# A change to a kernel

A Trainium2 kernel in raw Bass. Each change is traced through the code before it is run; then its result is given, and at the end why.

## The inputs

From the reference program:

~~~python
kernel_name = 'mk_adaln_ffn_d2_seqx_r4_59dd1c'
~~~

The reference program's inputs, by name, type and shape:

~~~text
x: float32 [8, 256, 512]
itok_Bx257_0_4111: int32 [8, 257]
itok_B_37_3939: int32 [8]
itok_B_0_6: int32 [8]
L0_cond_Wq: float32 [512, 512]
L0_cond_Wk: float32 [256, 512]
L0_cond_Wv: float32 [256, 512]
L0_cond_Wo: float32 [512, 512]
L0_cond_q_norm_scale: float32 [64]
L0_cond_k_norm_scale: float32 [64]
L0_cond_k_blocks: float32 [4112, 4, 16, 64]
L0_cond_v_blocks: float32 [4112, 4, 16, 64]
L0_ffn_gate_w: float32 [8, 512]
L0_ffn_W: float32 [512, 512]
L0_ffn_atoms: float32 [64, 4096]
L0_ffn_expert_atom_weights: float32 [8, 64]
L0_ffn_importance: float32 [8, 4096]
L0_ffn_mask_idx: int32 [4096]
L1_cond_W: float32 [512, 512]
L1_cond_A: float32 [8, 16, 512]
L1_cond_Bm: float32 [8, 512, 16]
L1_cond_scalings: float32 [8]
L1_ffn_gate_w: float32 [512, 8]
L1_ffn_fc1_w: float32 [8, 512, 512]
L1_ffn_fc1_b: float32 [8, 512]
L1_ffn_fc2_w: float32 [8, 512, 512]
L1_ffn_fc2_b: float32 [8, 512]
L1_ffn_alpha: float32 [8]
~~~

## The kernel

This version passes the check below. Parts that the changes do not touch are left out, as marked.

~~~python
import numpy as np
import concourse.bass as bass
from concourse import mybir
from contextlib import ExitStack
F32 = mybir.dt.float32
BF16 = mybir.dt.bfloat16
I32 = mybir.dt.int32
ALU = mybir.AluOpType
ACT = mybir.ActivationFunctionType
AX = mybir.AxisListType.X
P = 128
NB, T, D = 8, 256, 512
N = NB * T
NT = N // P
KC = D // P
NH, NG, HD = 8, 4, 64
BLK, NBLK = 16, 257
NPHYS = 16 * NBLK
SEQ = BLK * NBLK
WIN = 256
NJ = 2 * WIN
NC = NJ // P
KW = WIN + P
# ... lines 24 to 28 left out
NE = 8
# ... lines 30 to 34 left out
MW = 3
RANK = 16
BIG = 1e30
NQK = NH + NG
QK = NQK * HD
HEADS = (0, 2, 1, 3, 4, 6, 5, 7)
def words(region, off, dims, dt=F32, parts=P):
# ... lines 42 to 46 left out
        return a
# ... lines 48 to 54 stand in the diff
            return ctx.enter_context(nc.sbuf_tensor(name, shape, dt))
# ... lines 56 to 100 left out
        mask = words(R2, 8960, [2, KW])
        key_bias = words(R2, 9728, [2, KW])
# ... lines 103 to 109 left out
        a_rows = words(R3, 0, [NT, D])
# ... lines 111 to 116 left out
        fc1 = words(R2, 0, [KC, NE, D])
        fc2 = words(R1, 0, [KC, NE, D])
        b1_bc = words(R4, 0, [NE, D])
# ... lines 120 to 125 left out
        w1_t = words(R3, 5376, [KC, D])
        lora_a = words(R3, 7424, [KC, P])
        lora_b = sb("lora_b", [P, D])
        x2_rows = words(R4, 0, [NT, D])
# ... lines 130 to 133 left out
        band = sb("band", [P, KW], BF16)
        jrow = sb("jrow", [P, NJ], BF16)
        gate0 = sb("gate0", [P, KC, NE])
        gate1 = sb("gate1", [P, KC, NE])
        wo_g = sb("wo_g", [P, KC, NE])
        w1_g = sb("w1_g", [P, KC, NE])
        b_g = sb("b_g", [P, NE])
        lens_i = sb("lens_i", [P, NB], I32)
# ... lines 142 to 147 stand in the diff
        alpha_bc = sb("alpha_bc", [P, NE])
# ... lines 149 to 194 left out
        meta = sb("meta", [P, 2, NT, MW])
# ... lines 196 to 206 left out
        slot_i = sb("slot_i", [P, 2, NT], I32)
# ... lines 208 to 213 left out
        ps = ctx.enter_context(nc.psum_tensor("ps", [P, 8, 512], F32))
# ... lines 215 to 223 left out
        S = {}
# ... lines 225 to 231 stand in the diff
                     "l_in l_tx l_xt l_mm l_ye l_st k_in k_tx k_xt k_m1 k_hb k_hg k_th k_ht k_m2 k_ye k_yb k_st "
                     "c_in c_x1 c_tx c_xt c_xa c_xe c_h c_x2 c_g c_lg c_st").split():
            S2[name] = sem2(name)
        S4 = {name: [sem(f"{name}_{i}") for i in range(4)] for name in ("x_in", "qkv", "a1", "p1p")}
# ... lines 236 to 250 stand in the diff
                    out[x] = (bk, base[bk] + n[bk])
                    n[bk] += 1
            return out
        def periods(eng, period):
            period(0, "first", 0, 0)
            with eng.Fori(0, NB // 2 - 1) as i:
                period(2 * i + 1, "mid", 1, i)
# ... lines 258 to 261 left out
        def _(sp):
            for dst, src in (
# ... lines 264 to 267 left out
                sp.dma_start(dst, src).then_inc(S["rope_d"], 16)
            for dst, src in (
# ... lines 270 to 275 left out
                sp.dma_start(dst, src).then_inc(S["p0_dma"], 16)
            sp.wait_ge(S["w_qkv"], 16)
            for dst, src in (
# ... lines 279 to 281 left out
                sp.dma_start(dst, src).then_inc(S["sparse_d"], 16)
            chunked = "(k p) n -> p k n"
# ... lines 284 to 300 left out
            def zero_rows(b):
                sp.dma_start(xz[:, b], zero[:, 0:2 * D].unsqueeze(1).broadcast_to([P, NE, 2 * D])).then_inc(S["zrows"], 16)
# ... lines 303 to 313 left out
            sp.dma_start(w_o, d["wo_t"].rearrange(chunked, p=P)).then_inc(S["att_w"], 16)
# ... lines 315 to 320 stand in the diff
            sp.dma_start(q_in, qb_v[:, 1, :, :]).then_inc(S["q_ld"], 16)
            zero_rows(1)
            whole = "(p a) n -> p (a n)"
            sp.dma_start(d["acc0"].rearrange(whole, p=P), d["x"].rearrange(whole, p=P)).then_inc(S["acc_z"], 16)
# ... lines 325 to 337 stand in the diff
                    sp.dma_start(meta_in[:, s, :], meta_d[bass.ds(row, P), :]).then_inc(meta_load, 16)
                def rows_of(t):
                    return [sp.value_load(row_i[0:1, bass.ds(t + s, 1)], min_val=0, max_val=ROWS - P) for s in range(2)]
# ... lines 341 to 346 stand in the diff
                with sp.Fori(0, NTILE // 2 - 1) as i:
                    rows = rows_of(2 * i + 2)
                    for s in range(2):
                        sp.wait_ge(read[s], i + 1)
                        fetch(rows[s], s)
                    sp.wait_ge(meta_read, i + 1)
# ... lines 353 to 369 stand in the diff
            out_v = d["out"].rearrange("(t p) n -> p t n", p=P)
# ... lines 371 to 373 left out
            for s in range(2):
# ... lines 375 to 401 stand in the diff
                pass
        @block.gpsimd
        def _(po):
            po.iota(iot[:, 0:32], [[1, 32]], base=0, channel_multiplier=0)
            po.iota(iot[:, 32:33], [[0, 1]], base=0, channel_multiplier=1)
            po.iota(tile_ii[:], [[1, NTILE]], base=0, channel_multiplier=0)
# ... lines 408 to 420 left out
            po.memset(band[:], 0.0)
            po.drain()
            po.affine_select(out=tri[:], in_=tri[:], compare_op=ALU.is_gt, fill=0.0, base=0,
# ... lines 424 to 433 stand in the diff
            po.tensor_tensor(eq_low, eq_all, low[:].unsqueeze(1).broadcast_to([P, ST, P]), ALU.mult).then_inc(S["eql"], 1)
            def old_rows(b):
                for c in range(2):
                    col = c * NB + b
                    po.indirect_dma_start(out=kv[b % 2][:, c, :], out_offset=None, in_=d["kv_pool"],
                                          in_offset=bass.IndirectOffsetOnAxis(ap=old_idx[:, col:col + 1], axis=0)
                                          ).then_inc(S2["kvc"][b % 2], 16)
            def new_rows(b):
                for c in (2, 3):
                    col = c * NB + b
                    po.indirect_dma_start(out=kv[b % 2][:, c, :], out_offset=None, in_=d["new_kv"],
                                          in_offset=bass.IndirectOffsetOnAxis(ap=new_idx[:, col:col + 1], axis=0)
                                          ).then_inc(S2["kvd"][b % 2], 16)
                po.wait_ge(S2["kvc"][b % 2], 32 * (b // 2 + 1))
                for c in range(2):
                    col = c * NB + b
# ... lines 450 to 467 stand in the diff
                po.wait_ge(S2["p1w"][s], 32 * (NT // 2))
            for b in range(2):
                new_rows(b)
            po.wait_ge(S["cell_ok"], 1)
            po.wait_ge(S["zdone"], 16 * 11)
            mst = d["m_buf"][0:CELLS, :].rearrange("(k p r) e -> p k (r e)", k=KC, p=P)
            for b in range(NB):
# ... lines 475 to 478 left out
                if b < NB // 2:
                    for t in range(b * ST // 4, (b + 1) * ST // 4):
                        if t:
                            po.wait_ge(S["mscat"], 16 * t)
                        po.indirect_dma_start(out=d["m_buf"],
                                              out_offset=bass.IndirectOffsetOnAxis(ap=cell_i[:, t:t + 1], axis=0),
                                              in_=tot[:, t, :], in_offset=None, compute_op=ALU.add
                                              ).then_inc(S["mscat"], 16)
                if b == NB // 2 - 1:
                    po.wait_ge(S["mscat"], 16 * ST)
                    po.wait_ge(S["att_w"], 32)
                    po.wait_ge(S["tot_p"], 1)
# ... lines 491 to 497 stand in the diff
                        if m == 2 * KC - 2:
                            po.wait_ge(S["zrows"], 16 * (NB + 1))
                        po.wait_ge(S["mstage"], 16 * (m + 1))
                        po.tensor_tensor(m_w[:, k, :, r:r + 256], stage.rearrange("p (r e) -> p e r", e=NE),
                                         w0_t[:, k, r:r + 256].unsqueeze(1).broadcast_to([P, NE, 256]), ALU.add
                                         ).then_inc(S["m_done"], 1)
                        if m + 1 < 2 * KC:
                            m += 1
                            po.wait_ge(S["m_done"], m)
# ... lines 507 to 513 stand in the diff
                    if t and sums[0] is sums[1]:
# ... lines 515 to 518 left out
                    po.indirect_dma_start(out=sums[s],
                                          out_offset=bass.IndirectOffsetOnAxis(ap=tok_i[:, s:s + 1], axis=0),
                                          in_=y_sb[s], in_offset=None, bounds_check=N - 1, oob_is_err=False,
                                          compute_op=ALU.add).then_inc(stored[s], 16)
# ... lines 523 to 529 stand in the diff
            for s in range(2):
                po.wait_ge(S2["k_st"][s], 16 * (NTILE // 2))
        @block.tensor
        def _(pe):
            def chunks(out, lhs, rhs, first=True, last=True):
                for k in range(KC):
# ... lines 536 to 567 left out
            pe.wait_ge(S["wgt_ok"], 1)
# ... lines 569 to 574 stand in the diff
                    b, n = banks[qt]
                    wait(pe, bc[b], n)
                    turn4(ps[:, b, :], q_in[:, qt, :]).then_inc(bk[b], 1)
            def turn_k(s, banks):
                for p in range(2):
                    b, n = banks[p]
                    wait(pe, bc[b], n)
                    for c in range(NC):
                        m = pe.transpose(ps[:, b, c * P:(c + 1) * P], kv[s][:, c, p * P:(p + 1) * P], ident[:])
                    m.then_inc(bk[b], 1)
            def dots(B, u, s):
                qt, h = u // NH, HEADS[u % NH]
                g = h // 2
                base, p, jj = 64 * (g % 2), g // 2, (g // 2) * 2 + h % 2
                wait(pe, S["s_mx"], 16 * B + u - 1)
                pe.matmul(ps[:, 2 + u % 2, 0:KW], q_t[s][base:base + 64, jj, qt * P:(qt + 1) * P],
                          k_t[s][base:base + 64, p, qt * P:qt * P + KW], start=True, stop=True).then_inc(S["s_dot"], 1)
# ... lines 592 to 597 left out
            def mix(B, u, s):
                qt, h = u // NH, HEADS[u % NH]
                wait(pe, S["s_pe"], 16 * B + u + 1)
                if u % NH == 0:
                    wait(pe, S["s_norm"], 2 * B + qt - 1)
# ... lines 603 to 606 left out
            def tail(at, x, norms):
                b, n = at["o" + x]
                wait(pe, S["s_norm"], norms)
                wait(pe, bc[b], n)
                turn4(ps[:, b, :], o_sb).then_inc(bk[b], 1)
            def project(at, x):
                b, n = at["a" + x]
                wait(pe, bc[0], at["o" + x][1] + 1)
                wait(pe, bc[b], n)
                chunks(ps[:, b, :], lambda k: o_t[:, k, :], lambda k: w_o[:, k, :]).then_inc(bk[b], 1)
                b, n = at["g" + x]
                chunks(ps[:, b, 0:NE], lambda k: o_t[:, k, :], lambda k: wo_g[:, k, :]).then_inc(bk[b], 1)
            def count(at, n):
                b, m = at["rt"]
                wait(pe, S["r_sel"], n)
                wait(pe, bc[b], m)
                sel = selb16[:].rearrange("p t e -> p (t e)")
                pe.matmul(ps[:, b, 0:2 * NE], tri[:], sel, start=True, stop=True)
                pe.matmul(ps[:, b, 2 * NE:4 * NE], ones[:], sel, start=True, stop=True).then_inc(bk[b], 1)
            def period(B, kind, s, i):
# ... lines 627 to 634 stand in the diff
                    if u >= 3 or kind != "first":
                        mix(B if u >= 3 else B - 1, (u - 3) % 16, s if u >= 3 else 1 - s)
                    if u == 4 and "o1" in at:
                        tail(at, "1", 2 * B)
                    if u == 5 and "a1" in at:
                        project(at, "1")
# ... lines 641 to 647 stand in the diff
                        turn_k(1 - s, (at["k0"], at["k1"]))
# ... lines 649 to 656 left out
            pe.wait_ge(S["att_w"], 32)
            pe.wait_ge(S["cell_ok"], 1)
# ... lines 659 to 664 left out
            at = uses(NB, "after")
# ... lines 666 to 671 stand in the diff
                pe.wait_ge(load[s], 16 * i + 16)
                wait(pe, done[s], i)
                turn4(ps[:, s, :], xs_in[s]).then_inc(turned[s], 1)
            def layer0(i, more):
                es = [pe.value_load(ex_i[0:1, bass.ds(2 * i + s, 1)], min_val=0, max_val=NE - 1) for s in range(2)]
# ... lines 677 to 688 left out
            pe.wait_ge(S["w5"], 48)
# ... lines 690 to 693 left out
            def count1(n):
                wait(pe, S["r_sel"], NB + n)
# ... lines 696 to 698 left out
                pe.matmul(ps[:, 7, 64 + 2 * NE:64 + 4 * NE], ones[:], sel, start=True, stop=True).then_inc(S["c_rt"], 1)
            def linear(i, first, more):
                for s in range(2):
                    pe.wait_ge(S2["c_xt"][s], i + 1)
                    wait(pe, S2["c_xe"][s], i)
                    chunks(ps[:, 2 + s, 0:P], lambda k: lora_a[:, k, :], lambda k: x1_t[s][:, k, :]).then_inc(S2["c_xa"][s], 1)
                for s in range(2):
# ... lines 706 to 710 left out
                    pe.matmul(ps[:, 4 + s, :], xa_t[s], lora_b[:], start=False, stop=True).then_inc(S2["c_h"][s], 1)
                    if s == 1 and not first:
                        wait(pe, S["c_rtc"], i)
# ... lines 714 to 721 left out
            with pe.Fori(1, NT // 2 - 1) as i:
# ... lines 723 to 728 stand in the diff
            def layer1(i, more):
                es = [pe.value_load(ex_i[0:1, bass.ds(2 * i + s, 1)], min_val=0, max_val=NE - 1) for s in range(2)]
                for s in range(2):
                    pe.wait_ge(S2["k_xt"][s], i + 1)
                    wait(pe, S2["k_hb"][s], i)
                    chunks(ps[:, 2 + s, :], lambda k: xs_t[s][:, k, :], lambda k: fc1[:, k, es[s], :]
# ... lines 735 to 752 left out
        def _(ac):
            chunked = "(k p) n -> p k n"
            ac.dma_start(gate0[:], d["gate0_t"].rearrange(chunked, p=P)).then_inc(S["raw_dma"], 16)
            ac.dma_start(gate1[:], d["gate1"].rearrange(chunked, p=P)).then_inc(S["raw_dma"], 16)
            ac.dma_start(raw_wo, d["wo"].rearrange(chunked, p=P)).then_inc(S["raw_dma"], 16)
            ac.dma_start(raw_w1, d["w1"].rearrange(chunked, p=P)).then_inc(S["raw_dma"], 16)
            ac.dma_start(raw_b, d["b_o"].rearrange(chunked, p=P)).then_inc(S["raw_dma"], 16)
            ac.dma_start(wqkv, d["wqkv_t"].rearrange(chunked, p=P)).then_inc(S["w_qkv"], 16)
# ... lines 761 to 774 left out
            with ac.Fori(0, NT // 4) as i:
                for pair in range(2):
                    for x in range(2):
# ... lines 778 to 781 left out
                        ac.wait_ge(S2["p1w"][x], 64 * i + 32 * pair)
# ... lines 783 to 788 stand in the diff
            def out_of(use, dst):
                b, n = use
                wait(ac, bk[b], n + 1)
                ac.activation(dst, ps[:, b, :] if len(dst.shape) == 2 else ps[:, b, :].rearrange("p (a b) -> p a b", b=P),
                              ACT.Copy).then_inc(bc[b], 1)
# ... lines 794 to 820 left out
            for qt in range(2):
                out_of((qt, 0), q_t[0][:, :, qt * P:(qt + 1) * P])
            for p in range(2):
                out_of((p, 1), k_t[0][:, p, :])
            periods(ac, period)
# ... lines 826 to 832 stand in the diff
                    wait(ac, S2["l_mm"][s], i)
                    ac.activation(xs_t[s].rearrange(flat), ps[:, s, :], ACT.Copy).then_inc(S2["l_xt"][s], 1)
                ac.wait_ge(S["l_mi"], 32 * i + 32)
                wait(ac, S["l_mt"], i)
                ac.activation(ew[:], meta_in[:, :, 1:3], ACT.Exp).then_inc(S["l_ex"], 1)
            layer0(0)
            with ac.Fori(1, NTILE // 2) as i:
# ... lines 840 to 845 stand in the diff
                    wait(ac, S2["c_h"][s], i)
                    ac.activation(x1_t[s].rearrange(flat), ps[:, s, :], ACT.Copy).then_inc(S2["c_xt"][s], 1)
            def soft(i):
                ac.wait_ge(S["r_l"], i + 1)
                ac.activation(lg[:].rearrange(flat), lg[:].rearrange(flat), ACT.Exp).then_inc(S["r_lexp"], 1)
            turned(0)
            with ac.Fori(0, NT // 2 - 1) as i:
# ... lines 853 to 858 stand in the diff
                for s in range(2):
# ... lines 860 to 862 left out
        def _(ve):
# ... lines 864 to 895 left out
            TS(ang2, ang2, float(np.float32(np.pi / 2)), None, ALU.add).then_inc(S["rope_in"], 1)
# ... lines 897 to 904 left out
            TS(cell_i[:], ms_i[:], D - 1, 9, ALU.bitwise_and, ALU.logical_shift_left)
# ... lines 906 to 911 stand in the diff
# ... lines 912 to 915 left out
            for b in range(NB):
                s0 = ve.value_load(ints[0:1, b:b + 1], min_val=0, max_val=(SEQ - WIN + P) // BLK + 8)
# ... lines 918 to 985 left out
            ve.drain().then_inc(S["idx_ok"], 1)
# ... lines 987 to 1009 left out
            with ve.Fori(0, NT // 4) as i:
                for pair in range(2):
                    for x in range(2):
                        ve.wait_ge(S4["a1"][2 * pair + x], i + 1)
# ... lines 1014 to 1060 left out
            CP(cell_i[:], cell_f[:])
# ... lines 1062 to 1079 stand in the diff
                ve.memset(junk[:, 0:1], 0.0)
# ... lines 1081 to 1083 left out
                ve.tensor_tensor_reduce(out=msk_s[u % 2], in0=ps[:, 2 + u % 2, 0:KW], in1=mask[:, u // NH, :], scale=1.0,
# ... lines 1085 to 1087 left out
            def norm(B, qt):
                wait(ve, S["s_pv"], 16 * B + 8 * qt + 8)
# ... lines 1090 to 1097 left out
            def row(at, x, t):
                b, n = at["a" + x]
                wait(ve, bk[b], n + 1)
                ve.memset(junk[:, 2:3], 0.0)
                CP(a_rows[:, t, :], ps[:, b, :]).then_inc(bc[b], 1)
                b, n = at["g" + x]
                wait(ve, bk[b], n + 1)
                TS(lg[:, int(x), :], ps[:, b, 0:NE], 50.0, -50.0, ALU.min, ALU.max).then_inc(bc[b], 1)
# ... lines 1106 to 1109 left out
            def choose(layer):
                ve.drain()
                src = lg
                for c, oh in ((0, oh1), (1, oh2)):
                    red(rr[:], src[:])
                    ve.drain()
                    CP(best2[:, c, :], rr[:])
                    TT(t1[:], src[:], b3(rr[:]), ALU.is_equal)
                    ve.drain()
                    TT(t1[:], t1[:], rb(rev[:]), ALU.mult)
                    ve.drain()
                    red(rr[:], t1[:])
                    ve.drain()
# ... lines 1123 to 1133 stand in the diff
                        TT(t1[:], oh[:], rb(alpha_bc[:]), ALU.mult)
                        ve.drain()
                        red(rr[:], t1[:], ALU.add)
                        ve.drain()
                        CP(al[:, c, :], rr[:])
            def place(t, layer, pre, tot_b, done):
                ve.drain()
                if layer == 0:
                    TT(diff[:], best2[:, 1, :], best2[:, 0, :], ALU.subtract)
                else:
                    TT(diff[:], best2[:, 0, :], best2[:, 1, :], ALU.add)
                    ve.drain()
                    ve.reciprocal(rs2[:], diff[:])
                    ve.drain()
                    TT(best2[:], best2[:], rs2[:].unsqueeze(1).broadcast_to([P, 2, 2]), ALU.mult)
                TT(t1[:], pre.rearrange("p (t e) -> p t e", e=NE), rb(run[:]), ALU.add)
                CP(t2[:], tot_b.rearrange("p (t e) -> p t e", e=NE)).then_inc(*done)
                ve.drain()
                TT(t1[:, 1, :], t1[:, 1, :], t2[:, 0, :], ALU.add)
# ... lines 1153 to 1158 stand in the diff
                    ve.drain()
                    red(slot_f[:, c, :], t2[:], ALU.add)
                ve.drain()
                CP(slot_i[:, :, bass.ds(t, 2)], slot_f[:])
                if layer == 0:
                    CP(meta[:, :, bass.ds(t, 2), 1], diff[:].unsqueeze(1).broadcast_to([P, 2, 2]))
                    CP(meta[:, 1, bass.ds(t, 2), 2], diff[:])
# ... lines 1166 to 1176 stand in the diff
                    return ins
                ve.drain()
                step(TT(ntf[0][:], run[:], region0[:], ALU.subtract))
                step(TS(ntf[0][:], ntf[0][:], float(P - 1), None, ALU.add))
# ... lines 1181 to 1199 left out
                ve.drain().then_inc(S["r_ok"], 1)
                CP(run[:], region0[:])
            def period(B, kind, s, i):
                at = uses(B, kind)
                for u in range(2 * NH):
# ... lines 1205 to 1207 left out
                    if u == 3 and "o1" in at:
                        norm(B - 1, 1)
# ... lines 1210 to 1220 stand in the diff
                        row(at, "0", 2 * B)
            ve.memset(meta[:], 0.0)
            ve.drain()
            TS(meta[:, :, :, 0], iof[:, 0:NT].unsqueeze(1).broadcast_to([P, 2, NT]), float(P), 1.0, ALU.mult, ALU.add)
            ve.drain()
            TS(meta[:, :, :, 0], meta[:, :, :, 0], part[:, 0:1], None, ALU.add)
# ... lines 1227 to 1232 left out
            periods(ve, period)
# ... lines 1234 to 1243 stand in the diff
                ve.drain()
                ve.scalar_tensor_tensor(tok_f[:], tok_f[:], -1.0, meta_in[:, :, 0], ALU.add, ALU.add)
                ve.drain()
            with ve.Fori(0, NTILE // 2) as i:
                tokens(i, S["l_mi"])
                ve.wait_ge(S["l_ex"], i + 1)
# ... lines 1250 to 1253 left out
                TT(w_row[:], w_row[:], ew[:, :, 1], ALU.mult).then_inc(S["l_mt"], 1)
# ... lines 1255 to 1263 left out
            def make_x1(i, s):
                ve.wait_ge(S2["c_in"][s], 32 * i + 32)
                ve.memset(junk[:, 8 + s:9 + s], 0.0)
                if not isinstance(i, int) or i > 0:
                    ve.wait_ge(S2["c_st"][s], 16 * i)
# ... lines 1269 to 1271 left out
                TT(x1[s], x_row[s], y1[s], ALU.add).then_inc(S2["c_x1"][s], 1)
# ... lines 1273 to 1279 stand in the diff
                    TS(xa_t[s], ps[:, 2 + s, 0:P], sel_b[:, bass.ds(i, 1)], None, ALU.mult).then_inc(S2["c_xe"][s], 1)
                if more:
                    make_x1(i + 1, 0)
# ... lines 1283 to 1289 stand in the diff
                    ve.wait_ge(S2["c_g"][s], i + 1)
# ... lines 1291 to 1294 left out
                TT(lg[:], lg[:], b3(rr[:]), ALU.subtract).then_inc(S["r_l"], 1)
                ve.wait_ge(S["r_lexp"], i + 1)
                red(rr[:], lg[:], ALU.add)
                ve.drain()
# ... lines 1299 to 1313 stand in the diff
            def turned1(i):
                for s in range(2):
                    ve.wait_ge(S2["k_tx"][s], i + 1)
                    wait(ve, S2["k_m1"][s], i)
                    CP(xs_t[s].rearrange(flat), ps[:, s, :]).then_inc(S2["k_xt"][s], 1)
            def layer1(i, more):
                es = [ve.value_load(ex_i[0:1, bass.ds(2 * i + s, 1)], min_val=0, max_val=NE - 1) for s in range(2)]
                tokens(i, S["k_mi"])
                CP(w_row[:], meta_in[:, :, 1]).then_inc(S["k_mt"], 1)
                ve.drain()
                for s in range(2):
                    ve.wait_ge(S2["k_m1"][s], i + 1)
                    TT(h_sb[s], ps[:, 2 + s, :], b1_bc[:, es[s], :], ALU.add).then_inc(S2["k_hb"][s], 1)
                if isinstance(i, int):
                    ve.wait_ge(S["b2_d"], 16)
# ... lines 1329 to 1347 left out
def kernel(**inputs):
# ... lines 1349 to 1390 left out
    for name, v in ins.items():
        v = t(v)
        arrays["in_" + name] = v
        d[name] = nc.dram_tensor("in_" + name, v.shape, mybir.dt.from_np(v.dtype), kind="ExternalInput").ap()
    for name, shape in (("new_kv", [N, D]), ("qn", [N, D]), ("m_buf", [CELLS + P, NE]), ("xs", [ROWS, D]),
                        ("meta0", [ROWS, MW]), ("meta1", [ROWS, MW]),
# ... lines 1397 to 1402 stand in the diff
~~~

## The check

Each version is built for the chip and then run in the instruction-level simulator with its race detector on. The run must end, and the outputs must be finite and agree with the reference within bounds. A version can fail by a data race, a semaphore race, a deadlock, NaN or inf, wrong values, a read of memory that it has not written, or a refusal by the build. The simulator fills memory that was never written with NaN and refuses most reads of bytes that still belong to an earlier tile. The race detector takes semaphore waits and drains, with what follows from them, as order. Queue order serves between TensorE's matmuls and transposes, except in the row-tile case below; on another engine it does not order a compute instruction's write after an earlier compute instruction's read, whatever the distance. It also counts as data races, when nothing orders them, two engines on one PSUM bank and 32-partition quadrant, reads included; two matmuls from different row tiles of one tiling mode into one bank and quadrant; and two Pool instructions in which different Q7 cores both read or both write the same 16 partitions, the cores being counted from each operand's start partition. A wait on an engine's compute instruction covers its earlier compute instructions. Most reads of SBUF or PSUM bytes last written under another tensor's name are refused, padding included.

## Change 1, to the kernel above

~~~diff
--- before.py
+++ after.py
@@ -48,7 +48,7 @@
     names = "abcd"[:len(dims)]
     return a.rearrange(f"p ({' '.join(names)}) -> p {' '.join(names)}",
                        **{c: int(d) for c, d in zip(names[1:], dims[1:])})
-def program(nc, d):
+def program(nc, d, STOP=99):
     ctx = ExitStack()
     with ctx:
         def sb(name, shape, dt=F32):
@@ -142,6 +142,8 @@
         ints = sb("ints", [P, 64], I32)
         lens = sb("lens", [P, NB])
         lo = sb("lo", [P, NB])
+        neg_len = sb("neg_len", [P, NB])
+        room = sb("room", [P, NB])
         first = sb("first", [P, NB])
         adapt_i = sb("adapt_i", [P, NB], I32)
         scal_bc = sb("scal_bc", [P, NE])
@@ -225,7 +227,7 @@
         for name in ("rope_d p0_dma sparse_d w_qkv raw_dma consts zero_ok eqa eql rope_in rope_r rope_ok idx_ok eaw_in imp_s eaw_ok eaw_p eaw_c "
                      "delta wgt_ok tot_p cell_ok pre_w pre_c zdone zrows mscat "
                      "s_dot s_mx s_exp s_pt s_pe s_pv s_norm mstage m_done att_w q_ld "
-                     "r_sel r_slot r_ok l_ex l_mi k_mi l_mt k_mt r_l r_lexp acc_z xs_sc x2_sc x2_sc2 w5 b1_d b2_d fc1_d fc2_d c_rt c_rtc outs").split():
+                     "r_sel r_slot r_ok l_ex l_mi k_mi l_mt k_mt r_l r_lexp acc_z xs_sc x2_sc x2_sc2 mt_sc mt2_sc w5 b1_d b2_d fc1_d fc2_d c_rt c_rtc outs").split():
             S[name] = sem(name)
         S2 = {}
         for name in ("bk bc ssd rec root p1o p1w kvd kvc "
@@ -236,15 +238,14 @@
         def wait(eng, semaphore, value):
             if not isinstance(value, int) or value > 0:
                 eng.wait_ge(semaphore, value)
-        ORDER = (("o1", 0), ("a1", 1), ("g1", 0), ("q0", 0), ("q1", 1), ("rt", 0), ("k0", 0), ("k1", 1),
+        ORDER = (("o1", 0), ("a1", 1), ("g1", 0), ("q0", 0), ("q1", 1), ("k0", 0), ("k1", 1), ("rt", 1),
                  ("o0", 0), ("a0", 1), ("g0", 0))
         KINDS = {"first": ("q0", "q1", "k0", "k1", "o0", "a0", "g0"),
                  "mid": tuple(x for x, _ in ORDER),
                  "last": ("o1", "a1", "g1", "rt", "o0", "a0", "g0"),
                  "after": ("o1", "a1", "g1", "rt")}
         def uses(B, kind):
-            base = {"first": (2, 2), "mid": (7 * B - 1, 4 * B + 1), "last": (7 * B - 1, 4 * B + 1),
-                    "after": (7 * NB - 3, 4 * NB - 1)}[kind]
+            base = {"first": (2, 2), "mid": (6 * B, 5 * B), "last": (6 * B, 5 * B), "after": (6 * NB - 2, 5 * NB - 2)}[kind]
             n, out = [0, 0], {}
             for x, bk in ORDER:
                 if x in KINDS[kind]:
@@ -315,6 +316,13 @@
             sp.dma_start(w0_t, d["w0_t"].rearrange(chunked, p=P)).then_inc(S["att_w"], 16)
             for s in range(2):
                 sp.wait_ge(S2["p1w"][s], 32 * (NT // 2))
+            if STOP in (1, 11):
+                sp.wait_ge(S["idx_ok"], 1)
+                sp.wait_ge(S["cell_ok"], 1)
+                sp.wait_ge(S["att_w"], 32)
+                sp.dma_start(d["out"], d["qn" if STOP == 1 else "new_kv"]).then_inc(S["outs"], 16)
+                sp.wait_ge(S["outs"], 16)
+                return
             qb_v = d["qn"].rearrange("(b t p) n -> p b t n", t=2, p=P)
             sp.dma_start(q_in, qb_v[:, 0, :, :]).then_inc(S["q_ld"], 16)
             sp.wait_ge(S2["bk"][1], 1)
@@ -325,13 +333,19 @@
             sp.dma_start(d["acc1"].rearrange("(p a) n -> p a n", p=P).rearrange("p (c e) n -> p c (e n)", e=4),
                          zero.unsqueeze(1).broadcast_to([P, NT // 4, 2048])).then_inc(S["acc_z"], 16)
             with sp.Fori(0, NB - 2) as b:
-                sp.wait_ge(S2["bk"][1], 4 * b + 3)
+                sp.wait_ge(S2["bk"][1], 5 * b + 3)
                 sp.dma_start(q_in, qb_v[:, b + 2, :, :]).then_inc(S["q_ld"], 16)
                 zero_rows(b + 2)
             sp.dma_start(d["xs"][NE * N:ROWS, :].rearrange("(p a) n -> p (a n)", p=P),
                          zero[:, 0:D].unsqueeze(1).broadcast_to([P, (ROWS - NE * N) // P, D])
                          ).then_inc(S["zrows"], 16)
-            def expert_io(meta_d, load, read, meta_load, meta_read):
+            if STOP == 2:
+                sp.wait_ge(S["r_ok"], 1)
+                sp.wait_ge(S["zrows"], 16 * (NB + 1))
+                sp.dma_start(d["out"].rearrange("(t p) n -> p t n", p=P), a_rows).then_inc(S["outs"], 16)
+                sp.wait_ge(S["outs"], 16)
+                return
+            def expert_io(meta_d, load, read, meta_sent, meta_load, meta_read):
                 def fetch(row, s):
                     sp.dma_start(xs_in[s], d["xs"][bass.ds(row, P), :]).then_inc(load[s], 16)
                 def fetch_meta(row, s):
@@ -341,6 +355,7 @@
                 rows = rows_of(0)
                 for s in range(2):
                     fetch(rows[s], s)
+                sp.wait_ge(meta_sent, 32 * NT)
                 for s in range(2):
                     fetch_meta(rows[s], s)
                 yield
@@ -353,17 +368,10 @@
                     for s in range(2):
                         fetch_meta(rows[s], s)
             sp.wait_ge(S["r_ok"], 1)
-            sp.wait_ge(S["xs_sc"], 64 * NT)
+            sp.wait_ge(S["xs_sc"], 32 * NT)
             sp.wait_ge(S["zrows"], 16 * (NB + 1))
-            io = expert_io(d["meta0"], S2["l_in"], S2["l_tx"], S["l_mi"], S["l_mt"])
+            io = expert_io(d["meta0"], S2["l_in"], S2["l_tx"], S["mt_sc"], S["l_mi"], S["l_mt"])
             next(io)
-            sp.wait_ge(S["m_done"], 2 * KC)
-            fc1_v = d["fc1"].rearrange("e (k p) n -> p k e n", p=P)
-            for k in range(KC):
-                sp.dma_start(fc1[:, k], fc1_v[:, k]).then_inc(S["fc1_d"], 16)
-            sp.dma_start(w1_t, d["w1_t"].rearrange(chunked, p=P)).then_inc(S["w5"], 16)
-            sp.dma_start(lora_a, d["a_t"].rearrange(chunked, p=P)).then_inc(S["w5"], 16)
-            sp.dma_start(lora_b[:], d["b_t"]).then_inc(S["w5"], 16)
             for _ in io:
                 pass
             acc_v = [d[f"acc{x}"].rearrange("(t p) n -> p t n", p=P) for x in range(2)]
@@ -375,27 +383,31 @@
                 sp.wait_ge(S2["l_st"][s], 16 * (NTILE // 2))
             for s in range(2):
                 load_sums(s, s)
-            fc2_v = d["fc2"].rearrange("e (k p) n -> p k e n", p=P)
             def x_io(c0, c1):
                 with sp.Fori(c0, c1) as i:
                     for s in range(2):
                         sp.wait_ge(S2["c_x1"][s], i + 1)
                         load_sums(2 * i + 2 + s, s)
                         sp.dma_start(out_v[:, 2 * i + s, :], x1[s]).then_inc(S2["c_st"][s], 16)
-            for k in range(KC):
-                sp.dma_start(fc2[:, k], fc2_v[:, k]).then_inc(S["fc2_d"], 16)
-            x_io(0, 6)
-            sp.wait_ge(S["x2_sc"], 32 * NT)
-            sp.dma_start(b1_bc, d["b1"].partition_broadcast(P)).then_inc(S["b1_d"], 16)
-            x_io(6, NT // 2 - 1)
+            x_io(0, NT // 2 - 1)
             for s in range(2):
                 sp.wait_ge(S2["c_x1"][s], NT // 2)
                 sp.dma_start(out_v[:, NT - 2 + s, :], x1[s]).then_inc(S2["c_st"][s], 16)
+            if STOP == 5:
+                sp.wait_ge(S["r_ok"], 2)
+                sp.wait_ge(S["x2_sc2"], 16 * NT)
+                sp.wait_ge(S["mt2_sc"], 32 * NT)
+                sp.wait_ge(S["fc1_d"], 64)
+                sp.wait_ge(S["fc2_d"], 64)
+                sp.wait_ge(S["b1_d"], 16)
+                sp.wait_ge(S2["c_st"][0], 16 * (NT // 2))
+                sp.wait_ge(S2["c_st"][1], 16 * (NT // 2))
+                return
             sp.wait_ge(S["r_ok"], 2)
-            sp.wait_ge(S["x2_sc2"], 32 * NT)
+            sp.wait_ge(S["x2_sc2"], 16 * NT)
             for s in range(2):
                 sp.wait_ge(S2["c_tx"][s], NT // 2)
-            io = expert_io(d["meta1"], S2["k_in"], S2["k_tx"], S["k_mi"], S["k_mt"])
+            io = expert_io(d["meta1"], S2["k_in"], S2["k_tx"], S["mt2_sc"], S["k_mi"], S["k_mt"])
             next(io)
             sp.dma_start(b2_bc, d["b2"].partition_broadcast(P)).then_inc(S["b2_d"], 16)
             for _ in io:
@@ -424,10 +436,10 @@
                              pattern=[[1, P]], channel_multiplier=-1)
             po.affine_select(out=low[:], in_=low[:], compare_op=ALU.is_gt, fill=0.0, base=0,
                              pattern=[[-1, P]], channel_multiplier=1)
-            po.affine_select(out=band[:], in_=band[:], compare_op=ALU.is_gt, fill=-BIG, base=0,
+            po.affine_select(out=band[:], in_=band[:], compare_op=ALU.is_gt, fill=1.0, base=0,
                              pattern=[[1, KW]], channel_multiplier=-1)
             po.drain()
-            po.affine_select(out=band[:], in_=band[:], compare_op=ALU.is_ge, fill=-BIG, base=WIN,
+            po.affine_select(out=band[:], in_=band[:], compare_op=ALU.is_ge, fill=1.0, base=WIN,
                              pattern=[[-1, KW]], channel_multiplier=1)
             po.drain().then_inc(S["consts"], 1)
             po.wait_ge(S["eqa"], 1)
@@ -450,18 +462,18 @@
                     po.indirect_dma_start(out=kv[b % 2][:, c, :], out_offset=None, in_=d["new_kv"],
                                           in_offset=bass.IndirectOffsetOnAxis(ap=new_idx[:, col:col + 1], axis=0),
                                           bounds_check=N - 1, oob_is_err=False).then_inc(S2["kvd"][b % 2], 16)
-            def scatter(rows, meta_d, b, n, done):
+            def scatter(rows, meta_d, b, n, done, meta_done):
                 po.wait_ge(S["r_slot"], n)
-                for t in (2 * b, 2 * b + 1):
-                    for c in range(2):
-                        po.indirect_dma_start(out=d["xs"],
-                                              out_offset=bass.IndirectOffsetOnAxis(ap=slot_i[:, c, t:t + 1], axis=0),
-                                              in_=rows[:, t, :], in_offset=None).then_inc(done, 16)
-                        po.indirect_dma_start(out=meta_d,
-                                              out_offset=bass.IndirectOffsetOnAxis(ap=slot_i[:, c, t:t + 1], axis=0),
-                                              in_=meta[:, c, t, :], in_offset=None).then_inc(done, 16)
+                for dst, src, signal in ((d["xs"], lambda t, c: rows[:, t, :], done), (meta_d, lambda t, c: meta[:, c, t, :], meta_done)):
+                    for t in (2 * b, 2 * b + 1):
+                        for c in range(2):
+                            po.indirect_dma_start(out=dst,
+                                                  out_offset=bass.IndirectOffsetOnAxis(ap=slot_i[:, c, t:t + 1], axis=0),
+                                                  in_=src(t, c), in_offset=None).then_inc(signal, 16)
             po.wait_ge(S["idx_ok"], 1)
             po.wait_ge(S["pre_w"], 1)
+            if STOP in (1, 11):
+                return
             for b in range(2):
                 old_rows(b)
             for s in range(2):
@@ -491,7 +503,7 @@
                     po.dma_start(stage, mst[:, KC - 1, 0:2048]).then_inc(S["mstage"], 16)
                 if b >= 1:
                     po.wait_ge(S["zrows"], 16 * b)
-                    scatter(a_rows, d["meta0"], b - 1, b, S["xs_sc"])
+                    scatter(a_rows, d["meta0"], b - 1, b, S["xs_sc"], S["mt_sc"])
                 if b >= NB // 2:
                     for m in range(2 * (b - NB // 2), 2 * (b - NB // 2) + 2):
                         k, r = KC - 1 - m // 2, 256 * (m % 2)
@@ -507,7 +519,9 @@
                             po.dma_start(stage, mst[:, KC - 1 - m // 2, 2048 * (m % 2):2048 * (m % 2 + 1)]
                                          ).then_inc(S["mstage"], 16)
             po.wait_ge(S["zrows"], 16 * NB)
-            scatter(a_rows, d["meta0"], NB - 1, NB, S["xs_sc"])
+            scatter(a_rows, d["meta0"], NB - 1, NB, S["xs_sc"], S["mt_sc"])
+            if STOP <= 2:
+                return
             def accumulate(sums, made, stored):
                 for t in range(NTILE):
                     s = t % 2
@@ -523,7 +537,12 @@
             po.wait_ge(S["acc_z"], 32)
             accumulate((d["acc0"], d["acc1"]), S2["l_ye"], S2["l_st"])
             for b in range(NB):
-                scatter(x2_rows, d["meta1"], b, NB + b + 1, S["x2_sc"] if b < NB // 2 else S["x2_sc2"])
+                if b == NB - 2:
+                    po.wait_ge(S["x2_sc"], 16 * NT)
+                    po.dma_start(b1_bc, d["b1"].partition_broadcast(P)).then_inc(S["b1_d"], 16)
+                scatter(x2_rows, d["meta1"], b, NB + b + 1, S["x2_sc" if b < NB // 2 else "x2_sc2"], S["mt2_sc"])
+            if STOP <= 5:
+                return
             for s in range(2):
                 po.wait_ge(S2["c_st"][s], 16 * (NT // 2))
             accumulate((d["out"], d["out"]), S2["k_ye"], S2["k_st"])
@@ -569,6 +588,8 @@
             for t in range(ST):
                 m = pe.matmul(ps[:, 3, t * NE:(t + 1) * NE], eq_all[:, t, :], wgt[:, t, :], start=True, stop=True)
             m.then_inc(S["tot_p"], 1)
+            if STOP in (1, 11):
+                return
             bk, bc = S2["bk"], S2["bc"]
             def turn_q(s, banks):
                 for qt in range(2):
@@ -627,8 +648,8 @@
                 at = uses(B, kind)
                 for u in range(2 * NH):
                     if u == 0:
-                        wait(pe, bc[0], 7 * B - 3 if kind != "first" else 2)
-                        wait(pe, bc[1], 4 * B if kind != "first" else 2)
+                        wait(pe, bc[0], 6 * B - 2 if kind != "first" else 2)
+                        wait(pe, bc[1], 5 * B - 1 if kind != "first" else 2)
                     dots(B, u, s)
                     if u >= 2 or kind != "first":
                         turn_p(B if u >= 2 else B - 1, (u - 2) % 16)
@@ -641,7 +662,7 @@
                     if u == 7 and "q0" in at:
                         wait(pe, S["q_ld"], 16 * (B + 2))
                         turn_q(1 - s, (at["q0"], at["q1"]))
-                    if u == 9 and "rt" in at:
+                    if u == 11 and "rt" in at:
                         count(at, B)
                     if u == 10 and "k0" in at:
                         wait(pe, S2["kvd"][1 - s], 64 * (i + 2) if kind != "first" else 64)
@@ -666,6 +687,8 @@
             tail(at, "1", 2 * NB)
             project(at, "1")
             count(at, NB)
+            if STOP == 2:
+                return
             pe.wait_ge(S["r_ok"], 1)
             pe.wait_ge(S["m_done"], NB)
             def turn_x(load, done, turned, i, s):
@@ -723,6 +746,8 @@
                 linear(i, False, True)
             linear(NT // 2 - 1, False, False)
             count1(NT // 2)
+            if STOP == 5:
+                return
             pe.wait_ge(S["r_ok"], 2)
             pe.wait_ge(S["fc1_d"], 16 * KC)
             pe.wait_ge(S["fc2_d"], 16 * KC)
@@ -783,6 +808,8 @@
                         ac.activation(qkv_out[x][:, QK:2 * D], ps[:, 2 * s + 1, QK - D:D], ACT.Copy).then_inc(S4["a1"][s], 1)
                     ac.wait_ge(S2["rec"][0], 2 * i + pair + 1)
                     ac.activation(root[:].rearrange(flat), rstd[:].rearrange(flat), ACT.Sqrt).then_inc(S2["root"][0], 1)
+            if STOP in (1, 11):
+                return
             ac.wait_ge(S["eaw_p"], 1)
             ac.activation(eaw_t[:], ps[0:64, 2, 0:NE], ACT.Copy).then_inc(S["eaw_c"], 1)
             bk, bc = S2["bk"], S2["bc"]
@@ -826,7 +853,17 @@
             evac(NB - 1, 14)
             evac(NB - 1, 15)
             out_of(uses(NB, "after")["o1"], o_t.rearrange(flat))
-            ac.wait_ge(S["xs_sc"], 64 * NT)
+            if STOP == 2:
+                return
+            ac.wait_ge(S["xs_sc"], 32 * NT)
+            ac.wait_ge(S["m_done"], 2 * KC)
+            ac.wait_ge(S["r_ok"], 1)
+            ac.dma_start(w1_t, d["w1_t"].rearrange(chunked, p=P)).then_inc(S["w5"], 16)
+            ac.dma_start(lora_a, d["a_t"].rearrange(chunked, p=P)).then_inc(S["w5"], 16)
+            ac.dma_start(lora_b[:], d["b_t"]).then_inc(S["w5"], 16)
+            fc1_v = d["fc1"].rearrange("e (k p) n -> p k e n", p=P)
+            for k in range(KC):
+                ac.dma_start(fc1[:, k], fc1_v[:, k]).then_inc(S["fc1_d"], 16)
             def layer0(i):
                 for s in range(2):
                     ac.wait_ge(S2["l_tx"][s], i + 1)
@@ -840,6 +877,9 @@
                 layer0(i)
             for s in range(2):
                 ac.wait_ge(S2["l_st"][s], 16 * (NTILE // 2))
+            fc2_v = d["fc2"].rearrange("e (k p) n -> p k e n", p=P)
+            for k in range(KC):
+                ac.dma_start(fc2[:, k], fc2_v[:, k]).then_inc(S["fc2_d"], 16)
             def turned(i):
                 for s in range(2):
                     ac.wait_ge(S2["c_tx"][s], i + 1)
@@ -853,6 +893,8 @@
                 turned(i + 1)
                 soft(i)
             soft(NT // 2 - 1)
+            if STOP == 5:
+                return
             for s in range(2):
                 ac.wait_ge(S2["c_st"][s], 16 * (NT // 2))
             with ac.Fori(0, NTILE // 2) as i:
@@ -906,6 +948,8 @@
             TS(cell_j[:], ms_i[:], 9, None, ALU.arith_shift_right)
             ve.drain()
             CP(first[:], ints[:, 0:8])
+            TS(neg_len[:], lens[:], -1.0, None, ALU.mult)
+            TS(room[:], lens[:], -1.0, float(SEQ), ALU.mult, ALU.add)
             CP(lo[:], ints[:, 8:16])
             CP(part[:, 1:3], ints[:, 16:18])
             TS(rev[:], iof[:, 0:NE], -1.0, float(NE), ALU.mult, ALU.add)
@@ -1062,18 +1106,17 @@
             ve.wait_ge(S["tot_p"], 1)
             CP(tot[:].rearrange(flat), ps[:, 3, 0:ST * NE])
             ve.drain().then_inc(S["cell_ok"], 1)
+            if STOP in (1, 11):
+                return
             bk, bc = S2["bk"], S2["bc"]
             def build_mask(B, qt):
-                kb, tmp = key_bias[:, 0, :], key_bias[:, 1, :]
+                out1, out2 = key_bias[:, 0, :], key_bias[:, 1, :]
                 jr = jrow[:, qt * P:qt * P + KW]
-                TS(kb, jr, lens[:, bass.ds(B, 1)], 0.0, ALU.add, ALU.is_ge)
-                TS(tmp, jr, lens[:, bass.ds(B, 1)], float(SEQ), ALU.add, ALU.is_lt)
-                ve.drain()
-                TT(kb, kb, tmp, ALU.mult)
-                ve.drain()
-                TS(kb, kb, -1.0, BIG, ALU.add, ALU.mult)
-                ve.drain()
-                TT(mask[:, qt, :], band[:], kb, ALU.add)
+                ve.scalar_tensor_tensor(out1, jr, neg_len[:, bass.ds(B, 1)], band[:], ALU.is_lt, ALU.max)
+                ve.drain()
+                ve.scalar_tensor_tensor(out2, jr, room[:, bass.ds(B, 1)], out1, ALU.is_ge, ALU.max)
+                ve.drain()
+                TS(mask[:, qt, :], out2, -BIG, None, ALU.mult)
                 ve.drain()
             def top(B, u):
                 wait(ve, S["s_dot"], 16 * B + u + 1)
@@ -1123,11 +1166,13 @@
                     TT(oh[:], rb(rev[:]), b3(rr[:]), ALU.is_equal)
                     ve.drain()
                     if oh is oh1:
+                        yield
                         ve.scalar_tensor_tensor(t2[:].rearrange(flat), oh[:].rearrange(flat), -BIG, lg[:].rearrange(flat),
                                                 ALU.mult, ALU.add)
                         ve.drain()
                         src = t2
                 TT(selb16[:], oh1[:], oh2[:], ALU.add).then_inc(S["r_sel"], 1)
+                yield
                 if layer == 1:
                     for c, oh in ((0, oh1), (1, oh2)):
                         ve.drain()
@@ -1153,6 +1198,7 @@
                 TT(run[:], run[:], t2[:, 0, :], ALU.add)
                 ve.drain()
                 TT(run[:], run[:], t2[:, 1, :], ALU.add)
+                yield
                 for c, oh in ((0, oh1), (1, oh2)):
                     ve.drain()
                     TT(t2[:], t1[:], oh[:], ALU.mult)
@@ -1166,11 +1212,12 @@
                 else:
                     TT(meta[:, :, bass.ds(t, 2), 1], best2[:], al[:], ALU.mult)
                 ve.drain().then_inc(S["r_slot"], 1)
+                yield
             def place0(at, t):
                 b, n = at["rt"]
                 wait(ve, bk[b], n + 1)
                 ve.memset(junk[:, 3:4], 0.0)
-                place(t, 0, ps[:, b, 0:2 * NE], ps[:, b, 2 * NE:4 * NE], (bc[b], 1))
+                return place(t, 0, ps[:, b, 0:2 * NE], ps[:, b, 2 * NE:4 * NE], (bc[b], 1))
             def tiles():
                 def step(ins):
                     ve.drain()
@@ -1210,11 +1257,17 @@
                     if u == 6 and "a1" in at:
                         row(at, "1", 2 * B - 1)
                     if u == 7 and "rt" in at:
-                        choose(0)
-                    if u == 8 and kind != "last":
+                        chosen = choose(0)
+                        next(chosen)
+                    if u == 8 and "rt" in at:
+                        next(chosen)
+                    if u == 9 and kind != "last":
                         build_mask(B + 1, 0)
-                    if u == 10 and "rt" in at:
-                        place0(at, 2 * B - 2)
+                    if u == 12 and "rt" in at:
+                        placed = place0(at, 2 * B - 2)
+                        next(placed)
+                    if u == 13 and "rt" in at:
+                        next(placed)
                     if u == 11:
                         norm(B, 0)
                     if u == 14:
@@ -1234,10 +1287,13 @@
             norm(NB - 1, 1)
             at = uses(NB, "after")
             row(at, "1", NT - 1)
-            choose(0)
-            place0(at, NT - 2)
+            for part_of in (choose(0), place0(at, NT - 2)):
+                for _ in part_of:
+                    pass
             tiles()
-            ve.wait_ge(S["xs_sc"], 64 * NT)
+            if STOP == 2:
+                return
+            ve.wait_ge(S["xs_sc"], 32 * NT)
             def tokens(i, load):
                 ve.wait_ge(load, 32 * i + 32)
                 TS(tok_f[:], meta_in[:, :, 0], 0.0, float(4 * N), ALU.is_equal, ALU.mult)
@@ -1273,7 +1329,7 @@
             def place1(i):
                 ve.wait_ge(S["c_rt"], i + 1)
                 ve.memset(junk[:, 3:4], 0.0)
-                place(2 * i, 1, ps[:, 7, 64:64 + 2 * NE], ps[:, 7, 64 + 2 * NE:64 + 4 * NE], (S["c_rtc"], 1))
+                return place(2 * i, 1, ps[:, 7, 64:64 + 2 * NE], ps[:, 7, 64 + 2 * NE:64 + 4 * NE], (S["c_rtc"], 1))
             def linear(i, first, more):
                 for s in range(2):
                     ve.wait_ge(S2["c_xa"][s], i + 1)
@@ -1283,7 +1339,8 @@
                     make_x1(i + 1, 1)
                 for s in range(2):
                     if s == 1 and not first:
-                        place1(i - 1)
+                        for _ in place1(i - 1):
+                            pass
                     ve.wait_ge(S2["c_h"][s], i + 1)
                     ve.memset(junk[:, 5 + s:6 + s], 0.0)
                     CP(x2_rows[:, 2 * i + s, :], ps[:, 4 + s, :]).then_inc(S2["c_x2"][s], 1)
@@ -1299,15 +1356,19 @@
                 ve.reciprocal(rs2[:], rr[:])
                 ve.drain()
                 TT(lg[:], lg[:], b3(rs2[:]), ALU.mult)
-                choose(1)
+                for _ in choose(1):
+                    pass
             make_x1(0, 0)
             make_x1(0, 1)
             linear(0, True, True)
             with ve.Fori(1, NT // 2 - 1) as i:
                 linear(i, False, True)
             linear(NT // 2 - 1, False, False)
-            place1(NT // 2 - 1)
+            for _ in place1(NT // 2 - 1):
+                pass
             tiles()
+            if STOP == 5:
+                return
             ve.wait_ge(S["b1_d"], 16)
             for s in range(2):
                 ve.wait_ge(S2["c_st"][s], 16 * (NT // 2))
@@ -1397,6 +1458,6 @@
                         ("acc0", [N, D]), ("acc1", [N, D])):
         d[name] = nc.dram_tensor(name, shape, F32, kind="Internal").ap()
     d["out"] = nc.dram_tensor("out_x", [N, D], F32, kind="ExternalOutput").ap()
-    program(nc, d)
+    program(nc, d, 99)
     r = run_bass_kernel_spmd(nc, [arrays], core_ids=[0])
     return r.results[0]["out_x"].reshape(NB, T, D)
~~~

### Trace

1. Hunks in order.
- `program(nc, d, STOP=99)` and guarded early returns on every engine; the caller passes 99.
- New tiles `neg_len`, `room`, each [P, 8].
- New semaphores `mt_sc`, `mt2_sc`.
- `ORDER`: `rt` moves from bank 0 to bank 1, after `k1`; `uses` has new bases.
- SP: `q_in` wait becomes `5 * b + 3`; `expert_io` gains `meta_sent`; the fc1, w1, lora, fc2 and b1 loads leave SP.
- Pool: `band` fill becomes 1.0; `scatter` splits row and meta signals; the b1 load arrives.
- PE: period-start waits `6 * B - 2`, `5 * B - 1`; `count` moves from u 9 to u 11.
- ACT: takes the fc1, w1, lora and fc2 loads.
- DVE: `neg_len` and `room` computed; `build_mask` rewritten and moved to u 9; `choose` and `place` become generators; `place0` and `place1` return them; callers advance them.

2. STOP. With 99, `STOP in (1, 11)`, `STOP == 2`, `STOP <= 2`, `STOP == 5` and `STOP <= 5` are all false. No early return is taken, so these hunks emit nothing.

3. Semaphore number. The names come to 62 in `S`, 38 pairs in `S2` and 16 in `S4`: 154 in all. The Trainium skill's overview gives the 256 on the core, of which some are reserved, so two more likely fit.

4. Bank counts in `uses`. "first": base (2, 2); bank 0 takes q0, k0, o0, g0 and ends at 6; bank 1 takes q1, k1, a0 and ends at 5. "mid" at B = 1 is (6, 5), which matches. A mid period uses o1, g1, q0, k0, o0, g0 (6) and a1, q1, k1, rt, a0 (5). "last" at B = 7 is (42, 35), adding 4 and 3, which gives (46, 38). "after" is 48 - 2 = 46 and 40 - 2 = 38. The bases agree.

5. PE period-start waits. At B = 1 these are 4 and 4: k0 and k1 of the first period evacuated. At B = 4 they are 22 and 19: bank 0 base 18, k0 is the fourth use, giving 22; bank 1 base 15, a1, q1, k1, rt give 19. The extra `rt` evacuation comes from DVE at u 12 of the previous period, which needs nothing of PE's next period.

6. Can SP's `5 * b + 3` hang or load too soon? At b = 0, q1 is use 2, so 3 is exact. At b = 1, q1 completes at 7 and the wait is 8, so k1 is included. At b = 5 it is 28, and k1 of period 5 is use 27. It is reached, later than needed but before period b + 1 needs `q_ld`.

7. `count` at u 11 waits for k1's evacuation on bank 1. ACT's placement of that evacuation is in the left-out lines; whether it comes late enough to block cannot be read here. `r_sel` at count B comes from DVE u 8, ahead of u 11, and `place0` at u 12 waits after it.

8. Mask. `out1 = max(jr < -len, band)`, `out2 = max(jr >= SEQ - len, out1)`, mask = -BIG times that. The complement of the old valid range is 1, and `band` is 1 outside the window, so the values agree apart from the -2·BIG case and the sign of zero. Write-after-read on `mask[:, 0]`: `top` at u 7 reads it, and two `ve.drain()` calls stand before the new write at u 9. `key_bias` reuse is separated by the closing drain. Where `lens` is written lies in left-out lines; `neg_len` comes after a drain beside `CP(first...)`.

9. Scatter counts. Rows: 16 tiles × 2 × 16 = 512 = `32 * NT`, and meta the same. `x2_sc`: 8 tiles × 32 = 256 = `16 * NT`; `x2_sc2` likewise. SP no longer waits on `x2_sc`, but Pool waits for its full value before issuing the b = 6 scatter, and SP waits for all of `x2_sc2`, so the order follows.

10. Does DVE overwrite `meta` while layer 0's meta scatter still reads it? DVE now waits only `xs_sc`. However, `tokens` waits `l_mi`, whose DMA SP issues after `sp.wait_ge(meta_sent, 32 * NT)`. `place1` follows that loop, which settles both `meta` and `slot_i`.

11. Moved loads. ACT writes `w1_t`, `lora_a` (over `a_rows`) and `fc1` after `xs_sc`, `m_done` 8 and `r_ok` 1. Pool waited `zrows` 16·9 before the m = 6 addition, so `m_done` 8 carries the dropped `zrows` wait. `fc2` keeps its `l_st` waits. `b1_bc` covers R4 words 0 to 4095, which is `x2_rows` tiles 0 to 7; the Pool wait on `x2_sc` covers their scatters, and `r_slot` for b = 5 covers the earlier PE reads of `w_o`.

12. Generators inside a period. `choose(0)` stops after oh1 (u 7) and after `r_sel` (u 8); for layer 0 nothing remains. `place` stops after the `run` additions (u 12) and after `r_slot` (u 13). `place0` itself contains no `yield`: it is an ordinary function that emits `wait(ve, bk[b], n + 1)` and a memset when called, then returns the lazy generator. At u 12 that is harmless, as `choose` has already been emitted.

13. The tail on DVE: `for part_of in (choose(0), place0(at, NT - 2)):`. What is emitted first? Python builds the tuple before the first trip. `choose(0)` only creates a generator and emits nothing. `place0(...)` runs at once and emits its wait. Under "after", bank 1 starts at 38: a1 is use 38, rt is use 39, so DVE emits `wait bk[1] >= 40`, and only then come the instructions of `choose(0)`.

14. Who raises `bk[1]` to 40? PE: `project(at, "1")` brings it to 39, then `count(at, NB)` does `wait(pe, S["r_sel"], n)` with n = 8 before its matmuls. `r_sel` is raised by `choose(0)` in periods B = 1 to 7, which is seven times. The eighth is `TT(selb16...).then_inc(S["r_sel"], 1)` of the tail `choose(0)`, which sits on the DVE queue behind the wait for 40. DVE waits on PE and PE waits on DVE. No other `r_sel` increment exists before layer 1, which is also behind this wait. In the old code `choose(0)` was emitted as a call before `place0`, so this cycle is new.

15. Weighing. The tail cycle is independent of schedule. Counts, masks, scatters and moved loads close on printed lines, apart from the unseen ACT placement, which would also end as a hang. The forecast is that the run stops after the last attention period, with DVE at `bk[1] >= 40` and PE at `r_sel >= 8`.

Verdict before the run: it deadlocks (chance of passing: 2 in 100).

### Result

The version deadlocked.

~~~text
DeadlockException: Deadlock detected!
simulate(): machine quiescent with 6 timeline(s) still parked — deadlock:
  Core 0: DVE waits for PE, PE waits for DVE.
  The program has branches, so an instruction said to be still to come may never run.
  Core 0: DVE is stuck at I-5794 (Memset, kernel.py:1219): bk_1 (Sem163) is 39 and must be >= 40. PE I-2917 (Matmult, kernel.py:646) would add 1, but comes 2 instructions after I-2915, where PE is stuck.
  Core 0: PE is stuck at I-2915 (EventSemaphore, just before kernel.py:645): r_sel (Sem138) is 7 and must be >= 8. DVE I-5820 (TensorTensor, kernel.py:1174) would add 1, but comes 26 instructions after I-5794, where DVE is stuck; 3 more instructions would add to it.
  Core 0: ACT is stuck at I-4207 (EventSemaphore, just before kernel.py:861): xs_sc (Sem149) is 448 and must be >= 512. PL I-1016 (DMACopy, kernel.py:470) would add 16, but comes 1 instruction after I-1015, where PL is stuck; 3 more instructions would add to it.
  Core 0: PL is stuck at I-1015 (RegisterMove, just before kernel.py:470): r_slot (Sem139) is 7 and must be >= 8. DVE I-5842 (Drain, just before kernel.py:1226) would add 1, but comes 48 instructions after I-5794, where DVE is stuck; 3 more instructions would add to it.
  Core 0: SP is stuck at I-208 (EventSemaphore, just before kernel.py:354): r_ok (Sem140) is 0 and must be >= 1. DVE I-5879 (Drain, just before kernel.py:1248) would add 1, but comes 85 instructions after I-5794, where DVE is stuck; 1 more instruction would add to it.
~~~

## Trying a fix

Steps 13 and 14 found it: DVE's Memset I-5794 from `place0` wants `bk_1` 40 and sees 39; PE at I-2915 wants `r_sel` 8 and sees 7. The tail must exhaust `choose(0)` before calling `place0`; other printed calls already do so.

~~~diff
--- before.py
+++ after.py
@@ -1288,7 +1288,8 @@
             at = uses(NB, "after")
             row(at, "1", NT - 1)
-            for part_of in (choose(0), place0(at, NT - 2)):
-                for _ in part_of:
-                    pass
+            for _ in choose(0):
+                pass
+            for _ in place0(at, NT - 2):
+                pass
             tiles()
             if STOP == 2:
~~~

The eighth `r_sel` now precedes DVE's wait for `bk[1]` 40, so `count(at, NB)` can supply it, and `r_slot`, `xs_sc` and `r_ok` can follow. The patch adds no instruction and changes no count or space. The remaining risk lies past the old stop: the moved loads on ACT and Pool and the split scatter signals have not yet run. Their printed waits close, so a pass is favoured. Chance of passing: 87 in 100.

The patched version passed the check.

The run confirms the cause for the check; the patched version was not run on a chip. The patch cures the fault and gives up nothing. "The tail must exhaust" is too strict: making `place0` itself a generator would also do. Nor do the other calls exhaust it: `period` advances `choose(0)` twice. "Have not yet run" is false of layer 0's scatter signals: `xs_sc` stood at 448. No hunk was tested alone.

## Why change 1 failed

The rule is Python's: a function with `yield` emits nothing until it is advanced, and one without it emits when called. Before the change `choose(0)` was an ordinary call, so program order protected the tail. A chip would hang too (not run): the Trainium skill's page on debugging hangs lists unsatisfiable semaphore waits as a cause, and its PSUM page makes the VectorE queue strict FIFO.

The trace in hindsight. The forecast was right, and by the true cause. Step 13 decided it by asking what the tuple emits before the first trip; step 14 closed the cycle, and the message bears out both. Recounted: 62 + 76 + 16 = 154 semaphores, bases (46, 38), scatter totals 512 and 256.

Step 7 rested on left-out ACT lines, and step 8 left open where `lens` is written. Step 8's list of differences in value is also one short: the `band` tile is `BF16`, so outside the window the old mask held -BIG rounded to that type, while the new mask, an fp32 tile, holds -BIG itself. The run reaching the tail shows that `count` at u 11 does not block. The patched version differs only in the tail loops, so its pass settles the rest for the check, taken together: masks, split scatter signals, moved loads.

To carry over. When emitting helpers become generators, check which calls still emit at once: a plain function that emits a wait and then returns a generator puts that wait into the queue when it is called, ahead of whatever an earlier created generator has still to emit.
